# A change to a kernel

A Trainium2 kernel in Tile for eight cores. Each change is traced through the code before it is run; then its result is given, and at the end why.

## The inputs

From the reference program:

~~~python
kernel_name = 'mk_flamingo_gated_d1_seqx_r4_d8b72b'
~~~

The reference program's inputs, by name, type and shape, before any split over the cores:

~~~text
x: bfloat16 [8, 512, 256]
ctx_1024: bfloat16 [8, 1024, 256]
g_xattn: bfloat16 [1]
g_ffn: bfloat16 [1]
L0_xattn_cos: bfloat16 [1024, 32]
L0_xattn_sin: bfloat16 [1024, 32]
L0_xattn_ln_lat_g: bfloat16 [256]
L0_xattn_ln_lat_b: bfloat16 [256]
L0_xattn_ln_ctx_g: bfloat16 [256]
L0_xattn_ln_ctx_b: bfloat16 [256]
L0_xattn_Wq: bfloat16 [256, 1024]
L0_xattn_Wkv: bfloat16 [256, 2048]
L0_xattn_Wo: bfloat16 [1024, 256]
L0_xattn_bo: bfloat16 [256]
L0_ffn_router_w: bfloat16 [64, 256]
L0_ffn_correction_bias: bfloat16 [64]
L0_ffn_up_w: bfloat16 [64, 256, 128]
L0_ffn_down_w: bfloat16 [64, 128, 256]
L0_ffn_shared_up_w: bfloat16 [256, 512]
L0_ffn_shared_down_w: bfloat16 [512, 256]
~~~

## The kernel

This version passes the check below.

~~~python
from contextlib import ExitStack
import concourse.bass as bass
import concourse.tile as tile
from concourse import mybir
from concourse.masks import make_identity
F32 = mybir.dt.float32
BF = mybir.dt.bfloat16
ACT = mybir.ActivationFunctionType
ALU = mybir.AluOpType
AX = mybir.AxisListType
PSUM = bass.MemoryType.PSUM
DRAM = bass.MemoryType.DRAM
CLIP = 11.0
E_LO = 2.789468092868925e-10
EPS = 1e-5
def input_shard_spec():
    b = ("core_a", "core_b", "hbm")
    return {"x": (b, None, None), "ctx_1024": (b, None, None)}
def kernel(tc, ins, outs):
    nc = tc.nc
    V, S, G, T, SY = nc.vector, nc.scalar, nc.gpsimd, nc.tensor, nc.sync
    out = outs[0]
    def after(ins_, dep):
        tc.add_manual_dep(ins_.ins, dep.ins.name,
                          mybir.DependencyInfo(mybir.DependencyClass.Sync, mybir.DependencyReason.DATA),
                          reason="pace the load")
    es = ExitStack()
    con = es.enter_context(tc.tile_pool(name="con", bufs=1))
    pp = es.enter_context(tc.tile_pool(name="pp", bufs=2, space=PSUM))
    dr = es.enter_context(tc.tile_pool(name="dr", bufs=1, space=DRAM))
    eb = ExitStack()
    pb = eb.enter_context(tc.tile_pool(name="pb", bufs=1, side="right"))
    wb = eb.enter_context(tc.tile_pool(name="wb", bufs=2, side="right"))
    ea = ExitStack()
    pa = ea.enter_context(tc.tile_pool(name="pa", bufs=1))
    wa = ea.enter_context(tc.tile_pool(name="wa", bufs=2))
    idf = con.tile([128, 128], F32, name="idf")
    idb = con.tile([128, 128], BF, name="idb")
    make_identity(nc, idf[:])
    V.tensor_copy(idb[:], idf[:])
    mhalf = con.tile([128, 2], F32, name="mhalf")
    V.memset(mhalf[:], -0.5)
    epsc = con.tile([128, 3], F32, name="epsc")
    V.memset(epsc[:, 0:1], EPS)
    V.memset(epsc[:, 1:2], EPS * EPS)
    V.memset(epsc[:, 2:3], -CLIP)
    sgn = con.tile([128, 1], F32, name="sgn")
    for r in range(4):
        V.memset(sgn[r * 32:(r + 1) * 32, :], -1.0 if r % 2 == 0 else 1.0)
    ctx = pa.tile([128, 8, 256], BF, name="ctx")
    x = pa.tile([128, 4, 256], BF, name="x")
    wkv = pa.tile([128, 2, 2048], BF, name="wkv")
    wq = pa.tile([128, 2, 1024], BF, name="wq")
    wo = con.tile([128, 8, 256], BF, name="wo")
    cs = pa.tile([128, 2, 8, 32], BF, name="cs")
    lnp = pa.tile([128, 4, 2], BF, name="lnp")
    gts = con.tile([128, 2], BF, name="gts")
    bo = pa.tile([128, 256], BF, name="bo")
    rw = con.tile([64, 256], BF, name="rw")
    cbias = con.tile([128, 64], BF, name="cbias")
    upw = con.tile([128, 64, 2, 128], BF, name="upw")
    dnw = con.tile([128, 64, 256], BF, name="dnw")
    suw = con.tile([128, 2, 512], BF, name="suw")
    sdw = con.tile([128, 4, 256], BF, name="sdw")
    cin = ins["ctx_1024"][0, :, :].rearrange("(p i) d -> p i d", i=8)
    for c in range(4):
        (SY if c % 2 == 0 else S).dma_start(out=ctx[:, 2 * c:2 * c + 2, :], in_=cin[:, 2 * c:2 * c + 2, :])
    for j, nm in enumerate(("ln_ctx_g", "ln_ctx_b", "ln_lat_g", "ln_lat_b")):
        (SY if j % 2 == 0 else S).dma_start(out=lnp[:, j, :],
                                            in_=ins["L0_xattn_" + nm][:].rearrange("(p h) -> p h", h=2))
    wkvv = ins["L0_xattn_Wkv"][:, :].rearrange("(p h) c -> p h c", h=2)
    wqv = ins["L0_xattn_Wq"][:, :].rearrange("(p h) c -> p h c", h=2)
    SY.dma_start(out=wkv[:, :, 0:512], in_=wkvv[:, :, 0:512])
    S.dma_start(out=x[:], in_=ins["x"][0, :, :].rearrange("(p i) d -> p i d", i=4))
    S.dma_start(out=cs[:, 0], in_=ins["L0_xattn_cos"][:, :].rearrange("(p i) d -> p i d", i=8))
    S.dma_start(out=cs[:, 1], in_=ins["L0_xattn_sin"][:, :].rearrange("(p i) d -> p i d", i=8))
    SY.dma_start(out=wq[:, :, 0:512], in_=wqv[:, :, 0:512])
    SY.dma_start(out=wkv[:, :, 1024:1536], in_=wkvv[:, :, 1024:1536])
    SY.dma_start(out=wkv[:, :, 1536:2048], in_=wkvv[:, :, 1536:2048])
    SY.dma_start(out=wkv[:, :, 512:1024], in_=wkvv[:, :, 512:1024])
    SY.dma_start(out=wq[:, :, 512:1024], in_=wqv[:, :, 512:1024])
    G.dma_start(out=gts[:, 0:1], in_=ins["g_xattn"][None, :].to_broadcast([128, 1]))
    G.dma_start(out=gts[:, 1:2], in_=ins["g_ffn"][None, :].to_broadcast([128, 1]))
    G.dma_start(out=bo[:], in_=ins["L0_xattn_bo"][None, :].to_broadcast([128, 256]))
    G.dma_start(out=cbias[:], in_=ins["L0_ffn_correction_bias"][None, :].to_broadcast([128, 64]))
    G.dma_start(out=rw[:], in_=ins["L0_ffn_router_w"][:, :])
    SY.dma_start(out=wo[:], in_=ins["L0_xattn_Wo"][:, :].rearrange("(k p) c -> p k c", p=128))
    SY.dma_start(out=suw[:], in_=ins["L0_ffn_shared_up_w"][:, :].rearrange("(p h) c -> p h c", h=2))
    SY.dma_start(out=sdw[:], in_=ins["L0_ffn_shared_down_w"][:, :].rearrange("(k p) c -> p k c", p=128))
    def load_experts(c, dep):
        e0 = c * 8
        a = G.dma_start(out=upw[:, e0:e0 + 8],
                        in_=ins["L0_ffn_up_w"][e0:e0 + 8].rearrange("e (p h) c -> p e h c", h=2))
        b = G.dma_start(out=dnw[:, e0:e0 + 8], in_=ins["L0_ffn_down_w"][e0:e0 + 8].rearrange("e p c -> p e c"))
        after(a, dep)
        after(b, dep)
    def ln_stats(pool, src, tiles, nm):
        n = len(tiles)
        st = pool.tile([128, n, 6], F32, name=nm + "st")
        mv = pool.tile([128, n, 2], F32, name=nm + "mv")
        for k, i in enumerate(tiles):
            V.bn_stats(st[:, k, :], src[:, i, :])
        for k in range(n):
            V.bn_aggr(mv[:, k, :], st[:, k, :])
        return mv
    ln32 = pa.tile([128, 4, 2], F32, name="ln32")
    chat = pa.tile([128, 8, 256], BF, name="chat")
    ctxT = pa.tile([128, 2, 1024], BF, name="ctxT")
    latT = pa.tile([128, 2, 512], BF, name="latT")
    for half in range(2):
        tl = range(half * 4, half * 4 + 4)
        mv = ln_stats(pa, ctx, tl, f"c{half}")
        sd = pa.tile([128, 4], F32, name=f"csd{half}")
        S.activation(sd[:], mv[:, :, 1], ACT.Sqrt, bias=epsc[:, 0:1])
        rs = pa.tile([128, 4], F32, name=f"crs{half}")
        V.reciprocal(rs[:], sd[:])
        if half == 0:
            V.tensor_copy(ln32[:], lnp[:])
        for k, i in enumerate(tl):
            V.tensor_scalar(chat[:, i, :], ctx[:, i, :], mv[:, k, 0:1], rs[:, k:k + 1], ALU.subtract, ALU.mult)
        for h in range(2):
            pt = pp.tile([128, 512], BF, name="pt", tag="gen")
            for k, i in enumerate(tl):
                T.transpose(pt[:, k * 128:(k + 1) * 128], chat[:, i, h::2], idb[:])
            S.activation(ctxT[:, h, half * 512:(half + 1) * 512], pt[:], ACT.Identity,
                         bias=ln32[:, 1, h:h + 1], scale=ln32[:, 0, h:h + 1])
    mv = ln_stats(pa, x, range(4), "x")
    sd = pa.tile([128, 4], F32, name="xsd")
    S.activation(sd[:], mv[:, :, 1], ACT.Sqrt, bias=epsc[:, 1:2], scale=1.0 + EPS)
    rs = pa.tile([128, 4], F32, name="xrs")
    V.reciprocal(rs[:], sd[:])
    xhat = pa.tile([128, 4, 256], BF, name="xhat")
    for i in range(4):
        V.tensor_scalar(xhat[:, i, :], x[:, i, :], mv[:, i, 0:1], rs[:, i:i + 1], ALU.subtract, ALU.mult)
    for h in range(2):
        pt = pp.tile([128, 512], BF, name="pt", tag="gen")
        for i in range(4):
            T.transpose(pt[:, i * 128:(i + 1) * 128], xhat[:, i, h::2], idb[:])
        S.activation(latT[:, h, :], pt[:], ACT.Identity, bias=ln32[:, 3, h:h + 1], scale=ln32[:, 2, h:h + 1])
    cs4 = pa.tile([128, 2, 8, 4, 32], BF, name="cs4")
    for r in range(4):
        V.tensor_copy(cs4[:, :, :, r, :], cs[:])
    csT = pa.tile([128, 2, 1024], BF, name="csT")
    for c in range(2):
        for half in range(2):
            pt = pp.tile([128, 512], BF, name="pt", tag="gen")
            for i in range(4):
                T.transpose(pt[:, i * 128:(i + 1) * 128],
                            cs4[:, c, half * 4 + i].rearrange("p r d -> p (r d)"), idb[:])
            if c == 0:
                S.copy(csT[:, 0, half * 512:(half + 1) * 512], pt[:])
            else:
                V.tensor_scalar(csT[:, 1, half * 512:(half + 1) * 512], pt[:], sgn[:, 0:1], None, ALU.mult)
    th = con.tile([128, 2], F32, name="th")
    vv = pb.tile([128, 8, 16, 65], BF, name="vv")
    G.memset(vv[:, :, :, 64:65], 1.0)
    kT = pb.tile([128, 8, 1024], BF, name="kT")
    qT = pb.tile([128, 8, 512], BF, name="qT")
    attnT = [con.tile([128, 8, 256], BF, name=f"attnT{i}") for i in range(2)]
    from concourse.mybir import EngineType as ET
    es.enter_context(tc.manual_schedule(engines={ET.PE, ET.Activation, ET.DVE}))
    rot = [0]
    def ptile(nm):
        rot[0] += 1
        if rot[0] % 3 == 0:
            return pp.tile([128, 512], F32, name=nm, tag="y", bufs=1)
        return pp.tile([128, 512], F32, name=nm, tag="gen")
    def vpiece(c, st):
        pv = ptile("pv")
        for h in range(2):
            T.matmul(pv[:], ctxT[:, h, st * 128:(st + 1) * 128], wkv[:, h, 1024 + c * 512:1024 + (c + 1) * 512],
                     start=(h == 0), stop=(h == 1))
        dst = vv[:, st, c * 8:(c + 1) * 8, 0:64]
        s_ = pv[:].rearrange("p (a b) -> p a b", b=64)
        if st % 2 == 0:
            S.copy(dst, s_)
        else:
            V.tensor_copy(dst, s_)
    krs = {}
    def kpiece(p, c):
        if c == 0:
            krs[p] = wa.tile([128, 1024], BF, name="kr")
        kr = krs[p]
        pk = ptile("pk")
        for h in range(2):
            T.matmul(pk[:], wkv[:, h, p * 128:(p + 1) * 128], ctxT[:, h, c * 512:(c + 1) * 512],
                     start=(h == 0), stop=(h == 1))
        dep = S.copy(kr[:, c * 512:(c + 1) * 512], pk[:])
        if c == 1:
            ks = wa.tile([128, 1024], BF, name="ks")
            krs[p] = (kr, ks)
            for b in range(4):
                o = b ^ 1
                SY.dma_start(out=ks[b * 32:(b + 1) * 32, :], in_=kr[o * 32:(o + 1) * 32, :])
            load_experts(p, dep)
    def qpiece(p):
        pq = ptile("pq")
        for h in range(2):
            T.matmul(pq[:], wq[:, h, p * 128:(p + 1) * 128], latT[:, h, :], start=(h == 0), stop=(h == 1))
        V.tensor_copy(qT[:, p, :], pq[:])
    def rope1(p):
        t1 = wa.tile([128, 1024], BF, name="t1")
        V.tensor_tensor(t1[:], krs[p][0][:], csT[:, 0, :], ALU.mult)
        krs[p] = (t1, krs[p][1])
    def rope2(p):
        t1, ks = krs[p]
        t2 = wa.tile([128, 1024], BF, name="t2")
        V.tensor_tensor(t2[:], ks[:], csT[:, 1, :], ALU.mult)
        V.tensor_tensor(kT[:, p, :], t1[:], t2[:], ALU.add)
    sc_, pe_, pc_, av_, at_ = {}, {}, {}, {}, {}
    def dec(g):
        return g // 32, (g // 4) % 8, g % 4
    def qk(g):
        hf, p, u = dec(g)
        sc = pp.tile([128, 2, 2, 256], F32, name="sc", tag="sc")
        for s2 in range(2):
            st = 2 * u + s2
            for hh in range(2):
                a = hh * 64
                T.matmul(sc[:, hh, s2, :], kT[a:a + 64, p, st * 128:(st + 1) * 128],
                         qT[a:a + 64, p, hf * 256:hf * 256 + 256], start=True, stop=True)
        pe = wb.tile([128, 2, 2, 256], BF, name="pe", bufs=3)
        S.activation(pe[:], sc[:], ACT.Exp, bias=epsc[:, 2:3], scale=0.125)
        pe_[g] = pe
    def clip(g):
        pc = wb.tile([128, 2, 2, 256], BF, name="pc", bufs=4)
        V.tensor_scalar(pc[:], pe_.pop(g)[:], 1.0, E_LO, ALU.min, ALU.max)
        pc_[g] = pc
    def avm(g):
        hf, p, u = dec(g)
        if u == 0:
            av_[0] = pp.tile([128, 2, 2, 65], F32, name="av", tag="av", bufs=1)
        av, pc = av_[0], pc_.pop(g)
        for s2 in range(2):
            for hh in range(2):
                for nt in range(2):
                    T.matmul(av[:, hh, nt, :], pc[:, hh, s2, nt * 128:(nt + 1) * 128],
                             vv[:, 2 * u + s2, 2 * p + hh, :], start=(u + s2 + hh + nt == 0),
                             stop=(u == 3 and s2 == 1), skip_group_check=True)
        if u == 3:
            rc = wb.tile([128, 2, 2, 1], F32, name="rc")
            V.reciprocal(rc[:], av[:, :, :, 64:65])
            attn = wb.tile([128, 2, 2, 64], BF, name="attn")
            V.tensor_tensor(attn[:].rearrange("p n h d -> p h n d"), av[:, :, :, 0:64],
                            rc[:].to_broadcast([128, 2, 2, 64]), ALU.mult)
            at_[g] = attn
    def fin(g):
        hf, p, u = dec(g)
        attn = at_.pop(g)
        pt = pp.tile([128, 256], BF, name="pta", tag="gen")
        for nt in range(2):
            T.transpose(pt[:, nt * 128:(nt + 1) * 128], attn[:, nt].rearrange("p h d -> p (h d)"), idb[:])
        V.tensor_copy(attnT[hf][:, p, :], pt[:])
    for p in range(2):
        kpiece(p, 0)
        kpiece(p, 1)
        qpiece(p)
        if p == 0:
            for st in range(2):
                vpiece(0, st)
            rope1(0)
    for st in range(2, 6):
        vpiece(0, st)
    rope2(0)
    S.activation(th[:], gts[:], ACT.Tanh)
    xb = con.tile([128, 4, 256], F32, name="xb")
    def make_xb():
        tbo = pa.tile([128, 256], F32, name="tbo")
        V.tensor_scalar(tbo[:], bo[:], th[:, 0:1], None, ALU.mult)
        V.tensor_tensor(xb[:], x[:], tbo[:].unsqueeze(1).to_broadcast([128, 4, 256]), ALU.add)
    fills = {}
    def put(slot, *fs):
        fills.setdefault(slot, []).extend(fs)
    put(0, lambda: vpiece(0, 6), lambda: vpiece(0, 7), lambda: rope1(1))
    put(1, lambda: rope2(1))
    base = {2: 1, 3: 4, 4: 8, 5: 13, 6: 16, 7: 19}
    for p, s0 in base.items():
        put(s0, lambda p=p: kpiece(p, 0))
        put(s0 + 1, lambda p=p: kpiece(p, 1))
        put(s0 + 2, lambda p=p: qpiece(p), lambda p=p: rope1(p))
        put(s0 + 4, lambda p=p: rope2(p))
    for i, s0 in enumerate((7, 7, 11, 11, 12, 12, 15, 15)):
        put(s0, lambda i=i: vpiece(1, i))
    put(24, make_xb)
    x1 = con.tile([128, 4, 256], F32, name="x1")
    rT = con.tile([128, 2, 64], F32, name="rT")
    xTb = [con.tile([128, 2, 256], BF, name=f"xTb{i}") for i in range(2)]
    cBs = {}
    def trans(hf, pool, pf):
        if hf == 0:
            rwf = pf.tile([64, 256], F32, name="rwf")
            V.tensor_copy(rwf[:], rw[:])
            pt = pp.tile([128, 2, 64], F32, name="ptr", tag="gen")
            for h in range(2):
                T.transpose(pt[:, h, :], rwf[:, h::2], idf[0:64, 0:64])
            V.tensor_copy(rT[:], pt[:])
        mv1 = pf.tile([128, 2, 2], F32, name=f"mv1{hf}")
        st1 = pf.tile([128, 2, 6], F32, name=f"st1{hf}")
        prev = None
        def x1_(nt, po):
            V.scalar_tensor_tensor(x1[:, 2 * hf + nt, :], po[:], th[:, 0:1], xb[:, 2 * hf + nt, :], ALU.mult, ALU.add)
            V.bn_stats(st1[:, nt, :], x1[:, 2 * hf + nt, :])
            V.bn_aggr(mv1[:, nt, :], st1[:, nt, :])
        for nt in range(2):
            po = pp.tile([128, 256], F32, name="po", tag="gen")
            for k in range(8):
                T.matmul(po[:], attnT[hf][:, k, nt * 128:(nt + 1) * 128], wo[:, k, :], start=(k == 0), stop=(k == 7))
            if nt == 1:
                x1_(0, prev)
            prev = po
            yield
        x1_(1, prev)
        vt = pf.tile([128, 2], F32, name=f"vt{hf}")
        V.tensor_scalar(vt[:], mv1[:, :, 1], EPS, None, ALU.add)
        frs = pf.tile([128, 2], F32, name=f"frs{hf}")
        G.tensor_tensor(frs[:], vt[:], mhalf[:], ALU.pow)
        yield
        xn = pf.tile([128, 2, 256], F32, name="xn", tag="xn")
        for i in range(2):
            V.tensor_scalar(xn[:, i, :], x1[:, 2 * hf + i, :], mv1[:, i, 0:1], frs[:, i:i + 1],
                            ALU.subtract, ALU.mult)
        yield
        xTf = pf.tile([128, 2, 256], F32, name="xTf", tag="xTf")
        pt = pp.tile([128, 2, 256], F32, name="ptf", tag="gen")
        for h in range(2):
            for i in range(2):
                T.transpose(pt[:, h, i * 128:(i + 1) * 128], xn[:, i, h::2], idf[:])
        S.copy(xTb[hf][:], pt[:])
        yield
        V.tensor_copy(xTf[:], pt[:])
        yield
        plg = pp.tile([128, 2, 64], F32, name="plg", tag="gen")
        for i in range(2):
            for h in range(2):
                T.matmul(plg[:, i, :], xTf[:, h, i * 128:(i + 1) * 128], rT[:, h, :], start=(h == 0), stop=(h == 1))
        tl = lambda n, *sh, dt=F32: pf.tile([128, *sh], dt, name=n, tag="r_" + n)
        sco = tl("sco", 2, 64)
        S.activation(sco[:], plg[:], ACT.Exp, scale=-1.0)
        yield
        V.tensor_scalar(sco[:], sco[:], 1.0, None, ALU.add)
        V.reciprocal(sco[:], sco[:])
        sfc = tl("sfc", 2, 64)
        V.tensor_tensor(sfc[:], sco[:], cbias[:].unsqueeze(1).to_broadcast([128, 2, 64]), ALU.add)
        a = sfc[:].rearrange("p i (g e) -> p (i g) e", e=8)
        hi, lo = tl("hi", 16, 4), tl("lo", 16, 4)
        V.tensor_tensor(hi[:], a[:, :, 0:4], a[:, :, 4:8], ALU.max)
        V.tensor_tensor(lo[:], a[:, :, 0:4], a[:, :, 4:8], ALU.min)
        h2, m2, l2 = tl("h2", 16, 2), tl("m2", 16, 2), tl("l2", 16, 2)
        V.tensor_tensor(h2[:], hi[:, :, 0:2], hi[:, :, 2:4], ALU.max)
        V.tensor_tensor(m2[:], hi[:, :, 0:2], hi[:, :, 2:4], ALU.min)
        V.tensor_tensor(l2[:], lo[:, :, 0:2], lo[:, :, 2:4], ALU.max)
        V.tensor_tensor(l2[:], l2[:], m2[:], ALU.max)
        h3, m3, l3 = tl("h3", 16, 1), tl("m3", 16, 1), tl("l3", 16, 1)
        V.tensor_tensor(h3[:], h2[:, :, 0:1], h2[:, :, 1:2], ALU.max)
        V.tensor_tensor(m3[:], h2[:, :, 0:1], h2[:, :, 1:2], ALU.min)
        V.tensor_tensor(l3[:], l2[:, :, 0:1], l2[:, :, 1:2], ALU.max)
        V.tensor_tensor(l3[:], l3[:], m3[:], ALU.max)
        yield
        gs = tl("gs", 2, 8)
        V.tensor_tensor(gs[:].rearrange("p i g -> p (i g)"), h3[:, :, 0], l3[:, :, 0], ALU.add)
        g8 = tl("g8", 2, 8)
        for i in range(2):
            V.max(g8[:, i, :], gs[:, i, :])
        gm = tl("gm", 2, 8)
        V.tensor_tensor(gm[:], gs[:], g8[:, :, 3:4].to_broadcast([128, 2, 8]), ALU.is_ge)
        msk = tl("msk", 2, 64)
        V.tensor_tensor(msk[:].rearrange("p i (g e) -> p (i g) e", e=8), a,
                        gm[:].rearrange("p i g -> p (i g)").unsqueeze(2).to_broadcast([128, 16, 8]), ALU.mult)
        m8, rep = tl("m8", 2, 8), tl("rep", 2, 64)
        for i in range(2):
            V.max(m8[:, i, :], msk[:, i, :])
            V.match_replace(rep[:, i, :], m8[:, i, :], msk[:, i, :], -1e30)
        w = tl("w", 2, 64)
        V.tensor_tensor(w[:], rep[:], msk[:], ALU.is_lt)
        V.tensor_tensor(w[:], w[:], sco[:], ALU.mult)
        ws = tl("ws", 2)
        V.tensor_reduce(ws[:], w[:], AX.X, ALU.add)
        V.tensor_scalar(ws[:], ws[:], 1e-20, 0.4, ALU.add, ALU.mult)
        wr = tl("wr", 2, 1)
        V.reciprocal(wr[:, :, 0], ws[:])
        cmb = tl("cmb", 2, 64, dt=BF)
        V.tensor_tensor(cmb[:], w[:], wr[:].to_broadcast([128, 2, 64]), ALU.mult)
        yield
        pc = pp.tile([64, 256], BF, name="pcT", tag="gen")
        for i in range(2):
            T.transpose(pc[:, i * 128:(i + 1) * 128], cmb[:, i, :], idb[:])
        cT = con.tile([64, 256], BF, name=f"cT{hf}")
        V.tensor_copy(cT[:], pc[:])
        cd = dr.tile([64, 256], BF, name=f"cd{hf}")
        SY.dma_start(out=cd[:], in_=cT[:])
        cB = pool.tile([128, 64, 256], BF, name=f"cB{hf}")
        for c in range(8):
            SY.dma_start(out=cB[:, c * 8:(c + 1) * 8, :],
                         in_=cd[c * 8:(c + 1) * 8, :].unsqueeze(0).to_broadcast([128, 8, 256]))
        cBs[hf] = cB
        yield
    NE = 68
    class Ffn:
        def __init__(self, hf, work, blocks, tag, ytag, lag):
            self.hf, self.work, self.blocks, self.tag, self.lag = hf, work, blocks, tag, lag
            self.y = pp.tile([128, 2, 256], F32, name=f"y{hf}", tag=ytag, bufs=1)
            self.j = 0
            self.hs = {}
        def up(self, j):
            hf, bl = self.hf, self.blocks[j]
            n = len(bl)
            sc = pp.tile([128, n, 256], F32, name=f"u{hf}", tag=self.tag)
            for k, b in enumerate(bl):
                for h in range(2):
                    wt = suw[:, h, b * 128:(b + 1) * 128] if b < 4 else upw[:, b - 4, h, :]
                    T.matmul(sc[:, k, :], wt, xTb[hf][:, h, :], start=(h == 0), stop=(h == 1))
            r = self.work.tile([128, n, 256], BF, name=f"r{hf}")
            S.activation(r[:], sc[:], ACT.Relu)
            hh = self.work.tile([128, n, 256], BF, name=f"hh{hf}")
            if bl[0] < 4:
                V.tensor_tensor(hh[:], r[:], r[:], ALU.mult)
            else:
                q = self.work.tile([128, n, 256], BF, name=f"q{hf}")
                V.tensor_tensor(q[:], r[:], r[:], ALU.mult)
                V.tensor_tensor(hh[:], q[:], cBs[hf][:, bl[0] - 4:bl[0] - 4 + n, :], ALU.mult)
            self.hs[j] = hh
        def down(self, j):
            hh = self.hs.pop(j)
            for k, b in enumerate(self.blocks[j]):
                wt = sdw[:, b, :] if b < 4 else dnw[:, b - 4, :]
                for i in range(2):
                    T.matmul(self.y[:, i, :], hh[:, k, i * 128:(i + 1) * 128], wt,
                             start=(b == 0 and i == 0), stop=(b == NE - 1), skip_group_check=True)
        def step(self):
            nj = len(self.blocks)
            j = self.j
            if j >= nj + self.lag:
                return False
            if j < nj:
                self.up(j)
            if j >= self.lag:
                self.down(j - self.lag)
            self.j += 1
            return True
        def finish(self):
            while self.step():
                pass
            hf = self.hf
            yo = con.tile([128, 512], BF, name=f"yo{hf}")
            V.scalar_tensor_tensor(yo[:], self.y[:].rearrange("p a b -> p (a b)"), th[:, 1:2],
                                   x1[:, 2 * hf:2 * hf + 2, :].rearrange("p a b -> p (a b)"), ALU.mult, ALU.add)
            return yo
    def emit(hf, yo, ev):
        with tc.collective(replica_groups=[list(range(8))], shared_outs=[ev[:]], sems=1) as cc:
            (recv,) = cc.sems
            inc = cc.remote_dma_broadcast_einops(ev[:], yo[:], remote_sem=recv, repeat="R p f -> S p R f")
            cc.wait_inc(recv, inc, acquire=[ev[:]])
        SY.dma_start(out=out[:, :, :].rearrange("r (p i) d -> p r (i d)", i=4)[:, :, hf * 512:(hf + 1) * 512],
                     in_=ev[:])
    LAG = 2
    st = {}
    seqA = {}
    for s in (42, 44):
        seqA[s] = 1
    for s in range(48, 64):
        seqA[s] = 1
    for g in range(64):
        if g == 34:
            ea.close()
            ef = ExitStack()
            pf = ef.enter_context(tc.tile_pool(name="pf", bufs=1, reuse_waits="tile"))
            wf = ef.enter_context(tc.tile_pool(name="wf", bufs=3, reuse_waits="tile"))
            st["t"] = trans(0, pf, pf)
        qk(g)
        if g >= 1:
            clip(g - 1)
        for f in fills.get(g, ()):
            f()
        if g >= LAG:
            avm(g - LAG)
            if g % 4 == 2 and g > 4:
                fin(g - LAG - 1)
        if g >= 35:
            next(st["t"], None)
        for _ in range(seqA.get(g, 0)):
            if "f" not in st:
                st["f"] = Ffn(0, wf, [[2 * j, 2 * j + 1] for j in range(34)], "gen", "y", 2)
            st["f"].step()
    fA = st["f"]
    clip(63)
    avm(62)
    fA.step()
    avm(63)
    fA.step()
    fin(63)
    eb.close()
    eg = ExitStack()
    pg = eg.enter_context(tc.tile_pool(name="pg", bufs=1, side="right", reuse_waits="tile"))
    wg = eg.enter_context(tc.tile_pool(name="wg", bufs=3, side="right", reuse_waits="tile"))
    for _ in trans(1, pg, pf):
        fA.step()
    yoA = fA.finish()
    evA = pg.tile([128, 8, 512], BF, name="evA", tag="ev")
    emit(0, yoA, evA)
    fB = Ffn(1, wg, [[4 * j + k for k in range(4)] for j in range(17)], "sc", "av", 1)
    yoB = fB.finish()
    evB = pg.tile([128, 8, 512], BF, name="evB", tag="ev")
    emit(1, yoB, evB)
    eg.close()
    ef.close()
    es.close()
~~~

## The check

Each version is built for the chip and then run in the instruction-level simulator with its race detector on. The run must end, and the outputs must be finite and agree with the reference within bounds. A version can fail by a data race, a semaphore race, a deadlock, NaN or inf, wrong values, a read of memory that it has not written, or a refusal by the build. The simulator fills memory that was never written with NaN and refuses most reads of bytes that still belong to an earlier tile. Tile gives a tile its slot at its first write; tiles of one tag take their slots in the order in which the code first writes them, while other ready work may be reordered; a deadlock over slots is found when the kernel is built.

## Change 1, to the kernel above

~~~diff
--- before.py
+++ after.py
@@ -37,13 +37,11 @@
     idf = con.tile([128, 128], F32, name="idf")
     idb = con.tile([128, 128], BF, name="idb")
     make_identity(nc, idf[:])
-    V.tensor_copy(idb[:], idf[:])
-    mhalf = con.tile([128, 2], F32, name="mhalf")
+    G.tensor_copy(idb[:], idf[:])
+    mhalf = con.tile([128, 4], F32, name="mhalf")
     V.memset(mhalf[:], -0.5)
-    epsc = con.tile([128, 3], F32, name="epsc")
-    V.memset(epsc[:, 0:1], EPS)
-    V.memset(epsc[:, 1:2], EPS * EPS)
-    V.memset(epsc[:, 2:3], -CLIP)
+    warm = con.tile([128, 2], F32, name="warm")
+    S.activation(warm[:], mhalf[:, 0:2], ACT.Exp)
     sgn = con.tile([128, 1], F32, name="sgn")
     for r in range(4):
         V.memset(sgn[r * 32:(r + 1) * 32, :], -1.0 if r % 2 == 0 else 1.0)
@@ -64,29 +62,29 @@
     sdw = con.tile([128, 4, 256], BF, name="sdw")
     cin = ins["ctx_1024"][0, :, :].rearrange("(p i) d -> p i d", i=8)
     for c in range(4):
-        (SY if c % 2 == 0 else S).dma_start(out=ctx[:, 2 * c:2 * c + 2, :], in_=cin[:, 2 * c:2 * c + 2, :])
+        SY.dma_start(out=ctx[:, 2 * c:2 * c + 2, :], in_=cin[:, 2 * c:2 * c + 2, :])
+    S.dma_start(out=cs[:, 0], in_=ins["L0_xattn_cos"][:, :].rearrange("(p i) d -> p i d", i=8))
+    S.dma_start(out=cs[:, 1], in_=ins["L0_xattn_sin"][:, :].rearrange("(p i) d -> p i d", i=8))
+    S.dma_start(out=x[:], in_=ins["x"][0, :, :].rearrange("(p i) d -> p i d", i=4))
     for j, nm in enumerate(("ln_ctx_g", "ln_ctx_b", "ln_lat_g", "ln_lat_b")):
-        (SY if j % 2 == 0 else S).dma_start(out=lnp[:, j, :],
-                                            in_=ins["L0_xattn_" + nm][:].rearrange("(p h) -> p h", h=2))
+        G.dma_start(out=lnp[:, j, :], in_=ins["L0_xattn_" + nm][:].rearrange("(p h) -> p h", h=2))
     wkvv = ins["L0_xattn_Wkv"][:, :].rearrange("(p h) c -> p h c", h=2)
     wqv = ins["L0_xattn_Wq"][:, :].rearrange("(p h) c -> p h c", h=2)
     SY.dma_start(out=wkv[:, :, 0:512], in_=wkvv[:, :, 0:512])
-    S.dma_start(out=x[:], in_=ins["x"][0, :, :].rearrange("(p i) d -> p i d", i=4))
-    S.dma_start(out=cs[:, 0], in_=ins["L0_xattn_cos"][:, :].rearrange("(p i) d -> p i d", i=8))
-    S.dma_start(out=cs[:, 1], in_=ins["L0_xattn_sin"][:, :].rearrange("(p i) d -> p i d", i=8))
     SY.dma_start(out=wq[:, :, 0:512], in_=wqv[:, :, 0:512])
     SY.dma_start(out=wkv[:, :, 1024:1536], in_=wkvv[:, :, 1024:1536])
+    SY.dma_start(out=wkv[:, :, 512:1024], in_=wkvv[:, :, 512:1024])
     SY.dma_start(out=wkv[:, :, 1536:2048], in_=wkvv[:, :, 1536:2048])
-    SY.dma_start(out=wkv[:, :, 512:1024], in_=wkvv[:, :, 512:1024])
     SY.dma_start(out=wq[:, :, 512:1024], in_=wqv[:, :, 512:1024])
-    G.dma_start(out=gts[:, 0:1], in_=ins["g_xattn"][None, :].to_broadcast([128, 1]))
-    G.dma_start(out=gts[:, 1:2], in_=ins["g_ffn"][None, :].to_broadcast([128, 1]))
-    G.dma_start(out=bo[:], in_=ins["L0_xattn_bo"][None, :].to_broadcast([128, 256]))
-    G.dma_start(out=cbias[:], in_=ins["L0_ffn_correction_bias"][None, :].to_broadcast([128, 64]))
-    G.dma_start(out=rw[:], in_=ins["L0_ffn_router_w"][:, :])
-    SY.dma_start(out=wo[:], in_=ins["L0_xattn_Wo"][:, :].rearrange("(k p) c -> p k c", p=128))
-    SY.dma_start(out=suw[:], in_=ins["L0_ffn_shared_up_w"][:, :].rearrange("(p h) c -> p h c", h=2))
-    SY.dma_start(out=sdw[:], in_=ins["L0_ffn_shared_down_w"][:, :].rearrange("(k p) c -> p k c", p=128))
+    SY.dma_start(out=gts[:, 0:1], in_=ins["g_xattn"][None, :].to_broadcast([128, 1]))
+    SY.dma_start(out=gts[:, 1:2], in_=ins["g_ffn"][None, :].to_broadcast([128, 1]))
+    SY.dma_start(out=bo[:], in_=ins["L0_xattn_bo"][None, :].to_broadcast([128, 256]))
+    def late_loads():
+        SY.dma_start(out=cbias[:], in_=ins["L0_ffn_correction_bias"][None, :].to_broadcast([128, 64]))
+        SY.dma_start(out=rw[:], in_=ins["L0_ffn_router_w"][:, :])
+        SY.dma_start(out=wo[:], in_=ins["L0_xattn_Wo"][:, :].rearrange("(k p) c -> p k c", p=128))
+        SY.dma_start(out=suw[:], in_=ins["L0_ffn_shared_up_w"][:, :].rearrange("(p h) c -> p h c", h=2))
+        SY.dma_start(out=sdw[:], in_=ins["L0_ffn_shared_down_w"][:, :].rearrange("(k p) c -> p k c", p=128))
     def load_experts(c, dep):
         e0 = c * 8
         a = G.dma_start(out=upw[:, e0:e0 + 8],
@@ -107,50 +105,50 @@
     chat = pa.tile([128, 8, 256], BF, name="chat")
     ctxT = pa.tile([128, 2, 1024], BF, name="ctxT")
     latT = pa.tile([128, 2, 512], BF, name="latT")
-    for half in range(2):
-        tl = range(half * 4, half * 4 + 4)
-        mv = ln_stats(pa, ctx, tl, f"c{half}")
-        sd = pa.tile([128, 4], F32, name=f"csd{half}")
-        S.activation(sd[:], mv[:, :, 1], ACT.Sqrt, bias=epsc[:, 0:1])
-        rs = pa.tile([128, 4], F32, name=f"crs{half}")
-        V.reciprocal(rs[:], sd[:])
-        if half == 0:
+    cs4 = pa.tile([128, 2, 8, 4, 32], BF, name="cs4")
+    for c in range(2):
+        for r in range(4):
+            S.copy(cs4[:, c, :, r, :], cs[:, c])
+    csT = pa.tile([128, 2, 1024], BF, name="csT")
+    def cs_half(c, half):
+        pt = pp.tile([128, 512], BF, name="pt", tag="gen")
+        for i in range(4):
+            T.transpose(pt[:, i * 128:(i + 1) * 128], cs4[:, c, half * 4 + i].rearrange("p r d -> p (r d)"), idb[:])
+        dst = csT[:, c, half * 512:(half + 1) * 512]
+        if c == 0:
+            S.copy(dst, pt[:])
+        else:
+            S.activation(dst, pt[:], ACT.Identity, scale=sgn[:, 0:1])
+    for q in range(4):
+        tl = (2 * q, 2 * q + 1)
+        mv = ln_stats(pa, ctx, tl, f"c{q}")
+        ve = pa.tile([128, 2], F32, name=f"cve{q}")
+        V.tensor_scalar(ve[:], mv[:, :, 1], EPS, None, ALU.add)
+        rs = pa.tile([128, 2], F32, name=f"crs{q}")
+        G.tensor_tensor(rs[:], ve[:], mhalf[:, 0:2], ALU.pow)
+        if q == 0:
             V.tensor_copy(ln32[:], lnp[:])
         for k, i in enumerate(tl):
             V.tensor_scalar(chat[:, i, :], ctx[:, i, :], mv[:, k, 0:1], rs[:, k:k + 1], ALU.subtract, ALU.mult)
+        pt = pp.tile([128, 2, 256], BF, name="pt", tag="gen")
         for h in range(2):
-            pt = pp.tile([128, 512], BF, name="pt", tag="gen")
             for k, i in enumerate(tl):
-                T.transpose(pt[:, k * 128:(k + 1) * 128], chat[:, i, h::2], idb[:])
-            S.activation(ctxT[:, h, half * 512:(half + 1) * 512], pt[:], ACT.Identity,
+                T.transpose(pt[:, h, k * 128:(k + 1) * 128], chat[:, i, h::2], idb[:])
+            S.activation(ctxT[:, h, q * 256:(q + 1) * 256], pt[:, h, :], ACT.Identity,
                          bias=ln32[:, 1, h:h + 1], scale=ln32[:, 0, h:h + 1])
     mv = ln_stats(pa, x, range(4), "x")
-    sd = pa.tile([128, 4], F32, name="xsd")
-    S.activation(sd[:], mv[:, :, 1], ACT.Sqrt, bias=epsc[:, 1:2], scale=1.0 + EPS)
+    ve = pa.tile([128, 4], F32, name="xve")
+    V.tensor_scalar(ve[:], mv[:, :, 1], 1.0 + EPS, EPS * EPS, ALU.mult, ALU.add)
     rs = pa.tile([128, 4], F32, name="xrs")
-    V.reciprocal(rs[:], sd[:])
+    G.tensor_tensor(rs[:], ve[:], mhalf[:], ALU.pow)
     xhat = pa.tile([128, 4, 256], BF, name="xhat")
     for i in range(4):
         V.tensor_scalar(xhat[:, i, :], x[:, i, :], mv[:, i, 0:1], rs[:, i:i + 1], ALU.subtract, ALU.mult)
-    for h in range(2):
+    def lat_half(h):
         pt = pp.tile([128, 512], BF, name="pt", tag="gen")
         for i in range(4):
             T.transpose(pt[:, i * 128:(i + 1) * 128], xhat[:, i, h::2], idb[:])
         S.activation(latT[:, h, :], pt[:], ACT.Identity, bias=ln32[:, 3, h:h + 1], scale=ln32[:, 2, h:h + 1])
-    cs4 = pa.tile([128, 2, 8, 4, 32], BF, name="cs4")
-    for r in range(4):
-        V.tensor_copy(cs4[:, :, :, r, :], cs[:])
-    csT = pa.tile([128, 2, 1024], BF, name="csT")
-    for c in range(2):
-        for half in range(2):
-            pt = pp.tile([128, 512], BF, name="pt", tag="gen")
-            for i in range(4):
-                T.transpose(pt[:, i * 128:(i + 1) * 128],
-                            cs4[:, c, half * 4 + i].rearrange("p r d -> p (r d)"), idb[:])
-            if c == 0:
-                S.copy(csT[:, 0, half * 512:(half + 1) * 512], pt[:])
-            else:
-                V.tensor_scalar(csT[:, 1, half * 512:(half + 1) * 512], pt[:], sgn[:, 0:1], None, ALU.mult)
     th = con.tile([128, 2], F32, name="th")
     vv = pb.tile([128, 8, 16, 65], BF, name="vv")
     G.memset(vv[:, :, :, 64:65], 1.0)
@@ -185,19 +183,19 @@
         for h in range(2):
             T.matmul(pk[:], wkv[:, h, p * 128:(p + 1) * 128], ctxT[:, h, c * 512:(c + 1) * 512],
                      start=(h == 0), stop=(h == 1))
-        dep = S.copy(kr[:, c * 512:(c + 1) * 512], pk[:])
+        S.copy(kr[:, c * 512:(c + 1) * 512], pk[:])
         if c == 1:
             ks = wa.tile([128, 1024], BF, name="ks")
             krs[p] = (kr, ks)
             for b in range(4):
                 o = b ^ 1
                 SY.dma_start(out=ks[b * 32:(b + 1) * 32, :], in_=kr[o * 32:(o + 1) * 32, :])
-            load_experts(p, dep)
-    def qpiece(p):
-        pq = ptile("pq")
+    def qpiece(p, hf):
+        pq = ptile("pq") if hf == 0 else pp.tile([128, 512], F32, name="pq", tag="gen")
+        n0 = hf * 256
         for h in range(2):
-            T.matmul(pq[:], wq[:, h, p * 128:(p + 1) * 128], latT[:, h, :], start=(h == 0), stop=(h == 1))
-        V.tensor_copy(qT[:, p, :], pq[:])
+            T.matmul(pq[:, 0:256], wq[:, h, p * 128:(p + 1) * 128], latT[:, h, n0:n0 + 256], start=(h == 0), stop=(h == 1))
+        V.tensor_copy(qT[:, p, n0:n0 + 256], pq[:, 0:256])
     def rope1(p):
         t1 = wa.tile([128, 1024], BF, name="t1")
         V.tensor_tensor(t1[:], krs[p][0][:], csT[:, 0, :], ALU.mult)
@@ -205,7 +203,8 @@
     def rope2(p):
         t1, ks = krs[p]
         t2 = wa.tile([128, 1024], BF, name="t2")
-        V.tensor_tensor(t2[:], ks[:], csT[:, 1, :], ALU.mult)
+        dep = V.tensor_tensor(t2[:], ks[:], csT[:, 1, :], ALU.mult)
+        load_experts(p, dep)
         V.tensor_tensor(kT[:, p, :], t1[:], t2[:], ALU.add)
     sc_, pe_, pc_, av_, at_ = {}, {}, {}, {}, {}
     def dec(g):
@@ -220,7 +219,7 @@
                 T.matmul(sc[:, hh, s2, :], kT[a:a + 64, p, st * 128:(st + 1) * 128],
                          qT[a:a + 64, p, hf * 256:hf * 256 + 256], start=True, stop=True)
         pe = wb.tile([128, 2, 2, 256], BF, name="pe", bufs=3)
-        S.activation(pe[:], sc[:], ACT.Exp, bias=epsc[:, 2:3], scale=0.125)
+        S.activation(pe[:], sc[:], ACT.Exp, bias=-CLIP, scale=0.125)
         pe_[g] = pe
     def clip(g):
         pc = wb.tile([128, 2, 2, 256], BF, name="pc", bufs=4)
@@ -251,17 +250,23 @@
         for nt in range(2):
             T.transpose(pt[:, nt * 128:(nt + 1) * 128], attn[:, nt].rearrange("p h d -> p (h d)"), idb[:])
         V.tensor_copy(attnT[hf][:, p, :], pt[:])
-    for p in range(2):
-        kpiece(p, 0)
-        kpiece(p, 1)
-        qpiece(p)
-        if p == 0:
-            for st in range(2):
-                vpiece(0, st)
-            rope1(0)
-    for st in range(2, 6):
-        vpiece(0, st)
+    kpiece(0, 0)
+    kpiece(0, 1)
+    kpiece(1, 0)
+    kpiece(1, 1)
+    for c in range(2):
+        for half in range(2):
+            cs_half(c, half)
+    rope1(0)
+    lat_half(0)
+    lat_half(1)
+    vpiece(0, 0)
+    vpiece(0, 1)
+    qpiece(0, 0)
+    vpiece(0, 2)
     rope2(0)
+    vpiece(0, 3)
+    late_loads()
     S.activation(th[:], gts[:], ACT.Tanh)
     xb = con.tile([128, 4, 256], F32, name="xb")
     def make_xb():
@@ -271,17 +276,20 @@
     fills = {}
     def put(slot, *fs):
         fills.setdefault(slot, []).extend(fs)
-    put(0, lambda: vpiece(0, 6), lambda: vpiece(0, 7), lambda: rope1(1))
-    put(1, lambda: rope2(1))
-    base = {2: 1, 3: 4, 4: 8, 5: 13, 6: 16, 7: 19}
-    for p, s0 in base.items():
+    put(0, lambda: vpiece(0, 4), lambda: rope1(1), lambda: vpiece(0, 5))
+    put(1, lambda: vpiece(0, 6), lambda: qpiece(1, 0), lambda: rope2(1))
+    put(2, lambda: vpiece(0, 7))
+    for p in range(2, 8):
+        s0 = 4 * (p - 2) + (1 if p == 2 else 0)
         put(s0, lambda p=p: kpiece(p, 0))
         put(s0 + 1, lambda p=p: kpiece(p, 1))
-        put(s0 + 2, lambda p=p: qpiece(p), lambda p=p: rope1(p))
-        put(s0 + 4, lambda p=p: rope2(p))
-    for i, s0 in enumerate((7, 7, 11, 11, 12, 12, 15, 15)):
+        put(s0 + 2, lambda p=p: qpiece(p, 0), lambda p=p: rope1(p))
+        put(4 * p - 2, lambda p=p: rope2(p))
+    for i, s0 in enumerate((3, 7, 7, 11, 11, 15, 15, 19)):
         put(s0, lambda i=i: vpiece(1, i))
-    put(24, make_xb)
+    for p in range(8):
+        put(25 + p, lambda p=p: qpiece(p, 1))
+    put(27, make_xb)
     x1 = con.tile([128, 4, 256], F32, name="x1")
     rT = con.tile([128, 2, 64], F32, name="rT")
     xTb = [con.tile([128, 2, 256], BF, name=f"xTb{i}") for i in range(2)]
@@ -296,24 +304,30 @@
             V.tensor_copy(rT[:], pt[:])
         mv1 = pf.tile([128, 2, 2], F32, name=f"mv1{hf}")
         st1 = pf.tile([128, 2, 6], F32, name=f"st1{hf}")
-        prev = None
-        def x1_(nt, po):
-            V.scalar_tensor_tensor(x1[:, 2 * hf + nt, :], po[:], th[:, 0:1], xb[:, 2 * hf + nt, :], ALU.mult, ALU.add)
+        vt = pf.tile([128, 2], F32, name=f"vt{hf}")
+        frs = pf.tile([128, 2], F32, name=f"frs{hf}")
+        po = [None, None]
+        def wo_(nt):
+            po[nt] = pp.tile([128, 256], F32, name="po", tag="gen")
+            for k in range(8):
+                T.matmul(po[nt][:], attnT[hf][:, k, nt * 128:(nt + 1) * 128], wo[:, k, :], start=(k == 0), stop=(k == 7))
+        def x1_(nt):
+            V.scalar_tensor_tensor(x1[:, 2 * hf + nt, :], po[nt][:], th[:, 0:1], xb[:, 2 * hf + nt, :], ALU.mult, ALU.add)
+        def bn_(nt):
             V.bn_stats(st1[:, nt, :], x1[:, 2 * hf + nt, :])
-            V.bn_aggr(mv1[:, nt, :], st1[:, nt, :])
-        for nt in range(2):
-            po = pp.tile([128, 256], F32, name="po", tag="gen")
-            for k in range(8):
-                T.matmul(po[:], attnT[hf][:, k, nt * 128:(nt + 1) * 128], wo[:, k, :], start=(k == 0), stop=(k == 7))
-            if nt == 1:
-                x1_(0, prev)
-            prev = po
-            yield
-        x1_(1, prev)
-        vt = pf.tile([128, 2], F32, name=f"vt{hf}")
+        wo_(0)
+        yield
+        x1_(0)
+        wo_(1)
+        yield
+        bn_(0)
+        x1_(1)
+        yield
+        V.bn_aggr(mv1[:, 0, :], st1[:, 0, :])
+        bn_(1)
+        V.bn_aggr(mv1[:, 1, :], st1[:, 1, :])
         V.tensor_scalar(vt[:], mv1[:, :, 1], EPS, None, ALU.add)
-        frs = pf.tile([128, 2], F32, name=f"frs{hf}")
-        G.tensor_tensor(frs[:], vt[:], mhalf[:], ALU.pow)
+        G.tensor_tensor(frs[:], vt[:], mhalf[:, 0:2], ALU.pow)
         yield
         xn = pf.tile([128, 2, 256], F32, name="xn", tag="xn")
         for i in range(2):
@@ -325,9 +339,9 @@
         for h in range(2):
             for i in range(2):
                 T.transpose(pt[:, h, i * 128:(i + 1) * 128], xn[:, i, h::2], idf[:])
-        S.copy(xTb[hf][:], pt[:])
-        yield
-        V.tensor_copy(xTf[:], pt[:])
+        yield
+        S.copy(xTf[:], pt[:])
+        V.tensor_copy(xTb[hf][:], pt[:])
         yield
         plg = pp.tile([128, 2, 64], F32, name="plg", tag="gen")
         for i in range(2):
@@ -337,44 +351,44 @@
         sco = tl("sco", 2, 64)
         S.activation(sco[:], plg[:], ACT.Exp, scale=-1.0)
         yield
+        sfc = tl("sfc", 2, 64)
         V.tensor_scalar(sco[:], sco[:], 1.0, None, ALU.add)
-        V.reciprocal(sco[:], sco[:])
-        sfc = tl("sfc", 2, 64)
+        V.reciprocal(sco[:, 0, :], sco[:, 0, :])
+        yield
+        V.reciprocal(sco[:, 1, :], sco[:, 1, :])
         V.tensor_tensor(sfc[:], sco[:], cbias[:].unsqueeze(1).to_broadcast([128, 2, 64]), ALU.add)
+        yield
         a = sfc[:].rearrange("p i (g e) -> p (i g) e", e=8)
-        hi, lo = tl("hi", 16, 4), tl("lo", 16, 4)
-        V.tensor_tensor(hi[:], a[:, :, 0:4], a[:, :, 4:8], ALU.max)
-        V.tensor_tensor(lo[:], a[:, :, 0:4], a[:, :, 4:8], ALU.min)
-        h2, m2, l2 = tl("h2", 16, 2), tl("m2", 16, 2), tl("l2", 16, 2)
-        V.tensor_tensor(h2[:], hi[:, :, 0:2], hi[:, :, 2:4], ALU.max)
-        V.tensor_tensor(m2[:], hi[:, :, 0:2], hi[:, :, 2:4], ALU.min)
-        V.tensor_tensor(l2[:], lo[:, :, 0:2], lo[:, :, 2:4], ALU.max)
-        V.tensor_tensor(l2[:], l2[:], m2[:], ALU.max)
-        h3, m3, l3 = tl("h3", 16, 1), tl("m3", 16, 1), tl("l3", 16, 1)
-        V.tensor_tensor(h3[:], h2[:, :, 0:1], h2[:, :, 1:2], ALU.max)
-        V.tensor_tensor(m3[:], h2[:, :, 0:1], h2[:, :, 1:2], ALU.min)
-        V.tensor_tensor(l3[:], l2[:, :, 0:1], l2[:, :, 1:2], ALU.max)
-        V.tensor_tensor(l3[:], l3[:], m3[:], ALU.max)
-        yield
+        t8 = tl("t8", 16, 8)
+        for k in range(16):
+            V.max(t8[:, k, :], a[:, k, :])
+            if k % 6 == 5:
+                yield
         gs = tl("gs", 2, 8)
-        V.tensor_tensor(gs[:].rearrange("p i g -> p (i g)"), h3[:, :, 0], l3[:, :, 0], ALU.add)
+        V.tensor_tensor(gs[:].rearrange("p i g -> p (i g)"), t8[:, :, 0], t8[:, :, 1], ALU.add)
         g8 = tl("g8", 2, 8)
+        yield
         for i in range(2):
             V.max(g8[:, i, :], gs[:, i, :])
         gm = tl("gm", 2, 8)
         V.tensor_tensor(gm[:], gs[:], g8[:, :, 3:4].to_broadcast([128, 2, 8]), ALU.is_ge)
+        yield
         msk = tl("msk", 2, 64)
         V.tensor_tensor(msk[:].rearrange("p i (g e) -> p (i g) e", e=8), a,
                         gm[:].rearrange("p i g -> p (i g)").unsqueeze(2).to_broadcast([128, 16, 8]), ALU.mult)
-        m8, rep = tl("m8", 2, 8), tl("rep", 2, 64)
+        m8, rp = tl("m8", 2, 8), tl("rep", 2, 64)
         for i in range(2):
             V.max(m8[:, i, :], msk[:, i, :])
-            V.match_replace(rep[:, i, :], m8[:, i, :], msk[:, i, :], -1e30)
+        yield
+        for i in range(2):
+            V.match_replace(rp[:, i, :], m8[:, i, :], msk[:, i, :], -1e30)
         w = tl("w", 2, 64)
-        V.tensor_tensor(w[:], rep[:], msk[:], ALU.is_lt)
+        V.tensor_tensor(w[:], rp[:], msk[:], ALU.is_lt)
+        yield
         V.tensor_tensor(w[:], w[:], sco[:], ALU.mult)
         ws = tl("ws", 2)
         V.tensor_reduce(ws[:], w[:], AX.X, ALU.add)
+        yield
         V.tensor_scalar(ws[:], ws[:], 1e-20, 0.4, ALU.add, ALU.mult)
         wr = tl("wr", 2, 1)
         V.reciprocal(wr[:, :, 0], ws[:])
@@ -384,16 +398,16 @@
         pc = pp.tile([64, 256], BF, name="pcT", tag="gen")
         for i in range(2):
             T.transpose(pc[:, i * 128:(i + 1) * 128], cmb[:, i, :], idb[:])
+        yield
         cT = con.tile([64, 256], BF, name=f"cT{hf}")
         V.tensor_copy(cT[:], pc[:])
         cd = dr.tile([64, 256], BF, name=f"cd{hf}")
         SY.dma_start(out=cd[:], in_=cT[:])
         cB = pool.tile([128, 64, 256], BF, name=f"cB{hf}")
+        cBs[hf] = cB
         for c in range(8):
             SY.dma_start(out=cB[:, c * 8:(c + 1) * 8, :],
                          in_=cd[c * 8:(c + 1) * 8, :].unsqueeze(0).to_broadcast([128, 8, 256]))
-        cBs[hf] = cB
-        yield
     NE = 68
     class Ffn:
         def __init__(self, hf, work, blocks, tag, ytag, lag):
@@ -455,9 +469,9 @@
     LAG = 2
     st = {}
     seqA = {}
-    for s in (42, 44):
+    for s in (45, 49):
         seqA[s] = 1
-    for s in range(48, 64):
+    for s in range(57, 64):
         seqA[s] = 1
     for g in range(64):
         if g == 34:
@@ -475,7 +489,7 @@
             avm(g - LAG)
             if g % 4 == 2 and g > 4:
                 fin(g - LAG - 1)
-        if g >= 35:
+        if g >= 35 and st["t"]:
             next(st["t"], None)
         for _ in range(seqA.get(g, 0)):
             if "f" not in st:
@@ -497,7 +511,8 @@
     yoA = fA.finish()
     evA = pg.tile([128, 8, 512], BF, name="evA", tag="ev")
     emit(0, yoA, evA)
-    fB = Ffn(1, wg, [[4 * j + k for k in range(4)] for j in range(17)], "sc", "av", 1)
+    bl = [list(range(4 * j, 4 * j + 4)) for j in range(16)] + [[64, 65], [66], [67]]
+    fB = Ffn(1, wg, bl, "sc", "av", 2)
     yoB = fB.finish()
     evB = pg.tile([128, 8, 512], BF, name="evB", tag="ev")
     emit(1, yoB, evB)
~~~

### Trace

1. Hunks in order.
 - Constants: `idb` is copied on G; `mhalf` grows to 4 columns; `epsc` goes; `warm` is added.
 - Loads: queues are swapped, and five late loads go into `late_loads()`.
 - Normalisation: Sqrt plus reciprocal becomes `pow` on G; ctx runs in four quarters; `cs_half` and `lat_half` become functions.
 - `qpiece` is split by `hf`. `load_experts` moves to `rope2`. The Exp takes `bias=-CLIP`.
 - Preamble and `fills` are rearranged.
 - `trans` gets more yields and `V.max` for the group top two; `xTf` and `xTb` swap engines.
 - `seqA` moves, and `fB` gets 19 blocks with lag 2.

2. Does any reader of `epsc` remain? Its three readers were two Sqrt activations and the Exp. The Sqrt calls become `V.tensor_scalar(ve...)`, and the Exp becomes `bias=-CLIP`. No name is left dangling. The Trainium skill's page on ScalarE activation LUTs says scale and bias are immediates or `[128,1]` pointers, so -11.0 is legal for the engine. How the builder takes a float bias is not printed, and that stays a residual risk.

3. Is the new `pow` arithmetic the same? For ctx, (var+EPS)^-0.5 equals 1/sqrt(var+EPS). For x, var·(1+EPS)+EPS² matches the old scale and bias. Shapes: `rs` [128,2] with `mhalf[:, 0:2]`, then [128,4] with `mhalf[:]`. All operands are SBUF F32 on G, the same form as the existing `frs` line. `G.tensor_copy(idb, idf)` is SBUF to SBUF, so G touches no PSUM.

4. SBUF in the first phase, with slots rounded to 32 bytes.
 - `con`: idf 512, idb 256, mhalf/warm/sgn 96, wo 4096, gts 32, rw 512, cbias 128, upw and dnw 65536, suw and sdw 4096, th 32, attnT 8192, xb and x1 8192, rT 512, xTb 2048, cT 1024, yo 2048. Total 97312.
 - `pa`: ctx 4096, x 2048, wkv 8192, wq 4096, cs 1024, lnp/bo/ln32 576, chat 4096, ctxT 4096, latT 2048, statistics 4·160+192=832, xhat 2048, cs4 4096, csT 4096, tbo 1024. Total 42368.
 - `wa` 4·2·2048=16384. `pb` 16640+16384+8192=41216. `wb` 6144+8192+64+1024=15424.
 - Sum: 212704. The skill's SBUF page gives about 208 KiB usable, which is about 212,800. The old total was 256 less (statistics 384 instead of 640). It fits by about 100 bytes: tight, but inside.
 - Later phase: `pf` loses hi/lo/h2 and the like (1088 bytes) and gains `t8` (512), so it shrinks.

5. ctx quarters: `pt` [128,2,256] BF is 1 KiB in one `gen` bank. For h=0, PE transposes and ACT reads `pt[:, 0, :]`; for h=1, PE writes the same bank. Could that collide? It is one tile, and Tile serialises two engines on one bank within a tensor. Each run of 128 bf16 elements is even and 4-byte aligned, so the transposes' pair writes land correctly. q=3 fills `ctxT` columns 768:1024, so all 1024 are written.

6. Preamble. `kpiece(0,0)`, `(0,1)`, `(1,0)`, `(1,1)` take gen, gen, y, gen. Each is evacuated by the next `S.copy`. The four `cs_half` tiles are read by ACT at once. `rope1(0)` comes after both `csT` halves are emitted. `qpiece(0,0)` comes after `lat_half(0)` and `lat_half(1)`. `qk(0)` needs kT p=0 from `rope2(0)` and qT columns 0:256: both precede it.

7. Fills against first reads.
 - p=1: rope1 at slot 0, qpiece and rope2 at 1; `qk(4)` follows.
 - p=2: kpiece 1 and 2, qpiece and rope1 3, rope2 6; `qk(8)`.
 - p=7: 20, 21, 22, rope2 26; `qk(28)`.
 - Second half: `qpiece(p,1)` at 25+p, thus 25 to 32; first readers are `qk(32)` for p=0 (slot 25) and `qk(60)` for p=7 (slot 32). `wq` and `latT` live in `pa`, closed at g=34, after the last use. `make_xb` at 27 also precedes the close.
 - vv: `vpiece(0,7)` at slot 2; `avm(3)` at slot 5. `vpiece(1,0)` at 3 and `vpiece(1,7)` at 19; `avm(16)` at slot 18 needs st 0 and 1, `avm(19)` at slot 21 needs 6 and 7. All written in time.

8. `wa` has two slots per tag. kr2 at slot 1 needs kr0, read by `rope1(0)` and the ks0 DMA. ks2 at slot 2 needs `rope2(0)`. t1 of p=2 at slot 3 needs `rope2(0)`. p=4: kr4 at 8 needs `rope1(2)` at 3; ks4 at 9 needs `rope2(2)` at 6; t1 at 10 likewise. p=7: ks7 at 21 needs `rope2(5)` at 18. No cycle arises.

9. `trans(0)`: 19 yields, then a last segment. Calls begin at g=35, so call n runs at g=34+n. `wo_(0)` at 35 needs attnT[0] complete: `fin(31)` is at g=34. `xTb[0]` is written at call 7 (g=41), and `fA` first steps at 45. The `cBs[0]` assignment is in call 20 (g=54); `fA` step 2, the first to read it, is at 57. `next(..., None)` tolerates the ended generator.

10. Do `gen` slots deadlock under the manual order? po0 (35), po1 (36), pta (38): po0 is read at 36 before po1, po1 at 37. ptf (40) is read at 41, pta at 42, plg at 42. u0 at 45 and pcT at 53; pta at 54 takes the other slot, pcT is read at 54, and u0 at 57 follows. In `trans(1)` a `u0` sits between segments: po0, u, po1, u, and po1 is read before the third u. pcT, u, then the copy before `finish`. Every slot is freed earlier in engine order.

11. Routing: `V.max` over 8 elements gives the descending eight, so t8[0]+t8[1] equals the old h3+l3. The loop yields at k=5 and 11 and covers all 16 rows before `gs`. The reciprocal is split over i=0 and 1. `xTf` and `xTb` both read `pt` on ACT and DVE; same tile, so the bank is serialised.

12. `fB`: 16 blocks of four, then [64,65], [66], [67], covering 0 to 67. The cB slice for b=67 is 63:64. With lag 2, hh j-2, j-1 and j are live in 3 buffers; hh j-3 is used by `down(j-3)` before `up(j)`. `start` is on b=0 and `stop` at 67. `fA` takes 9+2+19=30 of 36 steps, and `finish` does six.

13. Loads: `cbias`, `rw`, `wo`, `suw` and `sdw` are issued before the g loop and read from g=35. `load_experts(7)` is issued at slot 26, and `fA` reads `upw` from 57. `dep` is a DVE instruction that precedes every reader, so no cycle follows.

14. Nothing found fails. The riskiest new access is the half-split qT, closed by `put(25 + p, lambda p=p: qpiece(p, 1))`. Residual doubts are the float bias at the builder and the SBUF margin of about 100 bytes. The forecast is a pass.

Verdict before the run: it passes the check (chance of passing: 75 in 100).

### Result

The version passed the check.

## Why change 1 passed

A near version deadlocked:

~~~text
concourse.bass_interp.DeadlockException: Deadlock detected!
Core 0, ins I-1243, BassTilePoolBoundary (release boundary of pool pa) from kernel.py::478 deadlocked waiting for instruction I-1376, InstMatmult from kernel.py::197 to complete in instruction I-1243
Core 0, ins I-1243, BassTilePoolBoundary (release boundary of pool pa) from kernel.py::478 deadlocked waiting for instruction I-1427, InstMatmult from kernel.py::197 to complete in instruction I-1243
Core 0, ins I-1243, BassTilePoolBoundary (release boundary of pool pa) from kernel.py::478 deadlocked waiting for instruction I-3065, BassTileRelease from test.py::544 to start in instruction I-1243
[cut]
~~~

From that version to this one:

~~~diff
--- before.py
+++ after.py
@@ -192,5 +192,5 @@
                 SY.dma_start(out=ks[b * 32:(b + 1) * 32, :], in_=kr[o * 32:(o + 1) * 32, :])
     def qpiece(p, hf):
-        pq = ptile("pq")
+        pq = ptile("pq") if hf == 0 else pp.tile([128, 512], F32, name="pq", tag="gen")
         n0 = hf * 256
         for h in range(2):
@@ -289,5 +289,5 @@
         put(s0, lambda i=i: vpiece(1, i))
     for p in range(8):
-        put(26 + 2 * p, lambda p=p: qpiece(p, 1))
+        put(25 + p, lambda p=p: qpiece(p, 1))
     put(27, make_xb)
     x1 = con.tile([128, 4, 256], F32, name="x1")
~~~

The easiest place to break is the lifetime of pool `pa`, which holds `wq` and `latT`. The loop runs `ea.close()` at the top of g == 34, before that iteration's `qk(g)` and fills, and then opens `pf`. The new second-half `qpiece(p, 1)` reads both tiles. With `put(25 + p, ...)` it runs at slots 25 to 32, so every read is emitted before the close. It also precedes its reader: `qk(32)` for p = 0 and `qk(60)` for p = 7.

The near version used `put(26 + 2 * p, ...)`: slots 26, 28, 30, 32, 34, 36, 38, 40. The pieces for p = 4 to 7 therefore came after the close. Its message says the release boundary of pool pa waits for `InstMatmult` instructions I-1376 and I-1427; both carry the line of the matmul that follows the `pq` line in `qpiece`.

The cycle's other half is cut, so only likely: at g = 35 `trans(0)` writes `rwf` in `pf`, which waits for the boundary, and PE, kept in program order by `manual_schedule`, holds its transposes ahead of the g = 36 matmuls. That the release of `pa` waits for matmuls numbered after it comes from the message; the slots come from the code. The lines of the message shown do not point at the other hunk, which picks a PSUM tag.

On a chip. No chip run of this version is shown, and a pass in the simulator leaves that open.

The trace in hindsight. The forecast was right, for the right reason. Step 7 decided it: it put `qpiece(p,1)` at "25 to 32", and noted that `wq` and `latT` "live in `pa`, closed at g=34, after the last use". The near version breaks exactly that.



The recounts agree: 212704 bytes and a margin of about 100 bytes, 19 yields in `trans`, `cBs[0]` set at g = 54 before its first use at 57, and 30 of 36 `fA` steps before `finish`. The result settles step 2's doubt, left to unseen builder behaviour, that `bias=-CLIP` might be refused, and step 4's doubt about space, for the build and the simulator.

To carry over. When work is deferred into later loop slots, compute the last slot of each deferred call and check that it comes before the close of every pool whose tiles the call reads, as well as before the first reader of what it writes.
